# A change to a kernel

A Trainium2 kernel in raw Bass. Each change is traced through the code before it is run; then its result is given, and at the end why.

## The inputs

From the reference program:

~~~python
kernel_name = 'mk_macaron_d1_jaxref_r8_9536fc'
_drawn_inputs = setup_inputs
def setup_inputs(seed: int=0):
    np.random.seed(seed)
    _w = jnp.asarray
    def _L0_attn_setup():
        import jax, jax.numpy as jnp
        import numpy as np
        B, T, D, S = (8, 512, 256, 128)
        def _layernorm(x, gamma, beta, eps=1e-05):
            mu = jnp.mean(x, axis=-1, keepdims=True)
            var = jnp.var(x, axis=-1, keepdims=True)
            return (x - mu) * jax.lax.rsqrt(var + eps) * gamma + beta
        key = jax.random.key(seed)
        ks = jax.random.split(key, 9)
        sd = 0.02
        return {'x': jax.random.normal(ks[0], (B, T, D), dtype=jnp.float32), 'gamma': jnp.ones((D,), dtype=jnp.float32), 'beta': jnp.zeros((D,), dtype=jnp.float32), 'W_in': jax.random.normal(ks[1], (D, 3 * S), dtype=jnp.float32) * sd, 'b_in': jnp.zeros((3 * S,), dtype=jnp.float32), 'W_out': jax.random.normal(ks[2], (S, D), dtype=jnp.float32) * sd, 'b_out': jnp.zeros((D,), dtype=jnp.float32), 'W_skip': jax.random.normal(ks[3], (D, D), dtype=jnp.float32) * sd, 'b_skip': jnp.zeros((D,), dtype=jnp.float32)}
    _L0_attn_in = _L0_attn_setup()
    def _L0_ffn_setup():
        import jax, jax.numpy as jnp
        import numpy as np
        import math
        N_EMBD = 256
        N_HEAD = 16
        HEAD_DIM = N_EMBD // N_HEAD
        B, T = (2, 256)
        key = jax.random.key(seed)
        k1, k2, k3 = jax.random.split(key, 3)
        x = jax.random.normal(k1, (B, T, N_EMBD), dtype=jnp.float32)
        W_gate = jax.random.normal(k2, (N_HEAD, N_EMBD), dtype=jnp.float32) * 0.02
        W_qkv = jax.random.normal(k3, (3 * N_EMBD, N_EMBD), dtype=jnp.float32) * 0.02
        return {'x': x, 'W_gate': W_gate, 'W_qkv': W_qkv}
    _L0_ffn_in = _L0_ffn_setup()
    _d = {'L0_attn_x': _L0_attn_in['x'], 'L0_attn_gamma': _L0_attn_in['gamma'], 'L0_attn_beta': _L0_attn_in['beta'], 'L0_attn_W_in': _L0_attn_in['W_in'], 'L0_attn_b_in': _L0_attn_in['b_in'], 'L0_attn_W_out': _L0_attn_in['W_out'], 'L0_attn_b_out': _L0_attn_in['b_out'], 'L0_attn_W_skip': _L0_attn_in['W_skip'], 'L0_attn_b_skip': _L0_attn_in['b_skip'], 'L0_ffn_W_gate': _L0_ffn_in['W_gate'], 'L0_ffn_W_qkv': _L0_ffn_in['W_qkv']}
    _x0 = _d['L0_attn_x']
    _d['L0_attn_x'] = jax.random.normal(jax.random.fold_in(jax.random.key(seed), 1), (1, 2048, 256), dtype=_x0.dtype)
    del _x0
    return _d
def setup_inputs(seed=0):
    import zlib
    import numpy as np
    out = dict(_drawn_inputs(seed))
    spreads = {'L0_attn_gamma': (1.0, 0.6),
     'L0_attn_beta': (0.0, 0.8),
     'L0_attn_b_in': (0.0, 0.8),
     'L0_attn_b_out': (0.0, 0.1),
     'L0_attn_b_skip': (0.0, 0.1)}
    factors = {'L0_attn_W_in': 3.771,
     'L0_attn_W_out': 3.696,
     'L0_ffn_W_gate': 4.967,
     'L0_ffn_W_qkv': 4.142}
    for name, (base, spread) in spreads.items():
        noise = np.random.default_rng([zlib.crc32(name.encode()), seed]).standard_normal(out[name].shape)
        drawn = base * np.exp(spread * noise) if base else spread * noise
        out[name] = jnp.asarray(drawn.astype(out[name].dtype))
    for name, factor in factors.items():
        out[name] = (out[name] * factor).astype(out[name].dtype)
    return out
~~~

## The kernel

This version passes the check below. Parts that the changes do not touch are left out, as marked.

~~~python
import concourse.bass as bass
from concourse import mybir
from contextlib import ExitStack
T = 2048
D = 256
H = 16
HD = D // H
S = 128
P = 128
EPS = 1e-5
NT = T // P
QW = 512
NCH = T // QW
TC = QW // P
GH = 4
NG = H // GH
UW = GH * QW
DC = D // P
VW = 32
RING = 3
NB = 3
LAG = 2
WARM_UP = 5
SCALE = 1.0 / HD ** 0.5
NEG = -1e30
LOWEST = -3e38
Q_PART = (0, 0, 1, 1, 2, 0)
K_PART = (0, 1, 0, 1, 0, 2)
KQ = HD * len(Q_PART)
KM = KQ + 2
def key_tiles(c):
    return TC * (c + 1)
def key_tile(c, j):
    return (TC * c + j, j) if j < TC else (j - TC, 0)
UNITS = [(0, c, g) for c in range(NCH) for g in range(NG)] \
    + [(1, c, g) for c in (1, 2, 3, 0) for g in range(NG)]
STEPS = [(u, j) for u, (_, c, _) in enumerate(UNITS) for j in range(key_tiles(c))]
FIRST = [next(s for s, (v, _) in enumerate(STEPS) if v == u) for u in range(len(UNITS))]
LAST = [max(s for s, (v, _) in enumerate(STEPS) if v == u) for u in range(len(UNITS))]
def max_banks(c):
    banks = [("diag", [(hh, i, (TC * c + i) * P, P, P * hh, 1) for hh in range(GH)]) for i in range(TC)]
    banks.append(("part", [(hh, 1, c * QW, P, P * hh, 0) for hh in range(GH)]))
    for h0 in (0, 2):
        banks.append(("part", [(hh, 2, c * QW, 2 * P, 2 * P * (hh - h0), 0) for hh in (h0, h0 + 1)]))
    for hh in range(GH):
        banks.append(("part", [(hh, 3, c * QW, 3 * P, 0, 0)]))
    for cc in range(c):
        for hh in range(GH):
            for i in range(TC):
                banks.append(("part", [(hh, i, cc * QW, QW, 0, 2 + cc)]))
    return banks
BANKS = [max_banks(c) for c in range(NCH)]
def prepare(l, c):
    return [("stats", l, c), ("norm", l, c), ("turn", l, c, 0), ("turn", l, c, 1), ("q", l, c, 0), ("gate", l, c),
            ("split", l, c, 0), ("pick", l, c), ("kv", l, c, 0), ("q", l, c, 1), ("qout", l, c, 0),
            ("choose", l, c, 0), ("kv", l, c, 1), ("split", l, c, 1), ("choose", l, c, 1),
            ("qin", l, c, 0), ("kv", l, c, 2), ("qout", l, c, 1), ("choose", l, c, 2),
            ("kv", l, c, 3), ("choose", l, c, 3), ("kpack", l, c), ("qin", l, c, 1), ("krest", l, c), ("keys", l, c)]
def branch(c):
    return [("stats", 2, c), ("norm", 2, c), ("turn", 2, c, 0), ("turn", 2, c, 1), ("gates", c, 0), ("gates", c, 2),
            ("gates", c, 1), ("scan", c), ("skip", c, 0), ("skip", c, 1), ("rec", c, 0), ("rec", c, 1), ("add", c)]
FIRST_WORK = [("weights", r) for r in range(6)] + [("wgate",)] + prepare(0, 0)
SIDE_WORK = [(-1, 9, prepare(0, 1)), (9, 11, [("bias",)]), (11, 30, prepare(0, 2)), (30, 60, prepare(0, 3)),
             (60, 75, branch(0)), (75, 95, prepare(1, 0)), (95, 110, branch(1)), (110, 130, prepare(1, 1)),
             (130, 145, branch(2)), (145, 165, prepare(1, 2)), (165, 185, branch(3)), (185, 215, prepare(1, 3))]
SIDE = [(a + (b - a) * n / len(work), e) for a, b, work in SIDE_WORK for n, e in enumerate(work)]
SIDE_KINDS = {e[0] for e in FIRST_WORK} | {e[0] for _, e in SIDE}
LENGTH = {
    "weights": (300, [("ACT", 400)]), "wgate": (150, [("ACT", 200)]), "bias": (400, [("DVE", 200)]),
    "stats": (0, [("DVE", 2200), ("POOL", 1500)]), "norm": (0, [("ACT", 2300)]), "turn": (400, [("ACT", 600)]),
    "gate": (2200, [("DVE", 500), ("ACT", 250)]), "pick": (0, [("DVE", 1500)]),
    "kv": (1720, [("DVE", 700)]), "choose": (0, [("DVE", 1050)]), "q": (1720, [("ACT", 600), ("DVE", 700)]),
    "split": (0, [("ACT", 650), ("POOL", 1200)]), "qout": (0, []), "qin": (0, []),
    "kpack": (0, [("ACT", 700), ("POOL", 350)]), "krest": (0, [("ACT", 350), ("POOL", 350)]),
    "keys": (300, [("ACT", 600)]), "gates": (1720, [("ACT", 700)]), "scan": (0, [("DVE", 1300), ("POOL", 1300)]),
    "skip": (1720, [("ACT", 1000)]), "rec": (900, [("DVE", 700)]), "add": (0, [("POOL", 2400)]),
# ... lines 77 to 79 left out
RINGED = {"weights", "wgate", "bias", "turn", "gate", "kv", "q", "keys", "gates", "skip", "rec", "fin", "row", "max"}
# ... lines 81 to 96 left out
def max_work():
    work = []
    for u, (_, c, _) in enumerate(UNITS):
        for n in range(len(BANKS[c])):
            work.append(("max", u, n))
            if n == 1 and u:
                work.append(("row", u - 1))
        work.append(("join", u))
    return work + [("row", len(UNITS) - 1)]
def lengths(e):
# ... lines 107 to 111 left out
        u, j = STEPS[e[1]]
        return 250 + 1.67 * (QW - P * key_tile(UNITS[u][1], j)[1]), []
    if e[0] == "max":
        kind, pieces = BANKS[UNITS[e[1]][1]][e[2]]
        cols = sum(p[3] for p in pieces)
        return 0.42 * cols + (215 if kind == "diag" else 0) + 12 * len(pieces), [("DVE", 90 + 1.05 * cols)]
    return LENGTH[e[0]]
def weave():
    at = dict(PE=0.0, ACT=0.0, DVE=0.0, POOL=0.0)
    ended, banks, order = {}, [], []
    side_end = [0.0]
    def start(e):
        t = banks[-RING] if e[0] in RINGED and len(banks) >= RING else 0.0
        if e[0] == "qk":
            s, hp = e[1:]
            u, j = STEPS[s]
            if j == 0:
                if ("row", u) not in ended:
                    return None
                t = max(t, ended["row", u] + 2500)
            return max(t, ended["qk", s - 1, hp]) if s else t
        if e[0] == "pv":
            u, j = STEPS[e[1]]
            t = max(t, ended["qk", e[1], 1] + (900 if j < TC else 0))
            return max(t, ended["oev", u - 1]) if u and j == 0 else t
        if e[0] == "fin":
            return max(t, ended["oev", e[1]])
        if e[0] in ("max", "row"):
            l, c, g = UNITS[e[1]]
            if ("keys", l, c) not in ended or ("qin", l, c, g // 2) not in ended:
                return None
            t = max(t, ended["keys", l, c], ended["qin", l, c, g // 2] + 9000)
            return max(t, ended["join", e[1]]) if e[0] == "row" else t
        if e[0] == "stats" and e[1]:
            before = ("add", e[2]) if e[1] == 1 else ("fin", NG * e[2] + NG - 1)
            return max(t, ended[before]) if before in ended else None
        if e[0] == "qin":
            t = max(t, ended["qout", e[1], e[2], e[3]] + 4500)
        if e[0] in SIDE_KINDS and e[0] not in ("kv", "q", "skip", "qin"):
            t = max(t, side_end[0])
        return t
    def place(e):
        pe, then = lengths(e)
        t = start(e)
        if pe:
            t = at["PE"] = max(at["PE"], t) + pe
        for engine, took in then:
            t = at[engine] = max(at[engine], t + 150) + took
        ended[e] = t
        if e[0] in RINGED:
            banks.append(t)
        if e[0] in SIDE_KINDS and e[0] not in ("qout", "qin"):
            side_end[0] = t
        order.append(e)
    for e in FIRST_WORK:
        place(e)
    main, maxima, side = main_work(), max_work(), list(SIDE)
# ... lines 169 to 183 left out
        elif e[0] == "qk":
            step = e[1]
        place(e)
    return order
ORDER = weave()
NO, RING_NO, KIND_COUNT = {}, {}, {}
for _e in ORDER:
# ... lines 191 to 194 left out
def read_by_scalar(e):
    return e[0] in ("weights", "wgate", "turn", "keys", "row", "skip") or (e[0] == "gates" and e[2] != 1)
FREED, _count = {}, {True: 0, False: 0}
# ... lines 198 to 200 left out
        FREED[_e] = _count[read_by_scalar(_e)]
RING_USERS = [_e for _e in ORDER if _e[0] in RINGED]
DIAGONAL = [j < TC for _, j in STEPS]
DIAGONAL_BEFORE = [sum(DIAGONAL[:s]) for s in range(len(STEPS))]
TURNS = [_e for _e in ORDER if _e[0] == "turn" and _e[3] == DC - 1]
def filled(e):
    return RING_NO[e] + 1
def prep_no(l, c):
    return NO["keys", l, c]
def unit_no(l, c, g):
    return UNITS.index((l, c, g))
def macaron_block(nc, x, gamma, beta, w_in, b_in, w_out, b_out, w_skip, b_skip, w_gate, w_qkv, out):
    f32, bf16 = mybir.dt.float32, mybir.dt.bfloat16
    ALU, ACT, AX = mybir.AluOpType, mybir.ActivationFunctionType, mybir.AxisListType.X
    q_scratch = nc.dram_tensor("q_scratch", (2 * NCH, 3, DC, P, QW), bf16, kind="Internal").ap()
    ctx = ExitStack()
    with ctx:
        def sb(name, shape, dt=f32):
            return ctx.enter_context(nc.sbuf_tensor(name, shape, dt))
        def pb(name, shape, dt=f32):
            return ctx.enter_context(nc.psum_tensor(name, shape, dt))
        def sem(name):
            return ctx.enter_context(nc.semaphore(name))
# ... lines 224 to 240 left out
        ident_b = sb("ident_b", [P, P], bf16)
        mask4 = sb("mask4", [P, GH, P], bf16)
# ... lines 243 to 251 left out
        shift = sb("shift", [P, TC])
# ... lines 253 to 265 left out
        kv = sb("kv", [P, TC, 2 * HD])
        k_rest = sb("k_rest", [P, TC, HD])
        k_rows = sb("k_rows", [P, TC, P], bf16)
        k_tl = sb("k_tl", [P, 2, T], bf16)
        v_l = sb("v_l", [P, 2, NT, VW])
        q_part = sb("q_part", [P, 3, DC, QW], bf16)
        q_rest = sb("q_rest", [P, DC, QW])
        q_t = sb("q_t", [P, NCH * NG * UW], bf16)
        mxp = sb("mxp", [P, GH * TC, NCH + 1])
        mxf = sb("mxf", [P, GH * TC])
        mx2 = sb("mx2", [P, 2 * GH * TC], bf16)
        m_row = sb("m_row", [2 * GH * TC, 2, P], bf16)
# ... lines 278 to 289 left out
        ps_s = [pb(f"ps_s{i}", [P, 2, QW]) for i in range(2)]
        ps_x = [pb(f"ps_x{i}", [P, QW]) for i in range(RING)]
        ps_o = pb("ps_o", [P, QW])
        def bank_of(e):
            return ps_x[RING_NO[e] % RING]
        def as_rows(bank):
            return bank[0:2 * GH * TC, 0:P // 2].bitcast(bf16)
# ... lines 297 to 301 left out
        s_qw = [sem(f"s_qw{b}") for b in range(DC)]
        s_qt = [[sem(f"s_qt{n}_{b}") for b in range(DC)] for n in range(2 * NCH)]
        s_md = [sem(f"s_md{i}") for i in range(2)]
        s_out = sem("s_out")
        s_fill = sem("s_fill")
        s_rd = sem("s_rd")
        s_ra = sem("s_ra")
# ... lines 309 to 315 left out
        s_c1 = sem("s_c1")
# ... lines 317 to 339 left out
        block = ctx.enter_context(nc.Block())
        def bands(c):
            return x_sb[:, TC * c:TC * c + TC, :]
        def unit_cols(c, g):
            return slice((NG * c + g) * UW, (NG * c + g + 1) * UW)
        def scores_done(u):
            return 2 * (LAST[u] + 1)
        @block.sync
        def _(sp):
            sp.dma_start(bands(0), x[0, 0:QW, :].rearrange("(t p) d -> p t d", p=P)).then_inc(s_xld[0], 16)
            for c in range(1, NCH):
                sp.dma_start(bands(c), x[0, c * QW:(c + 1) * QW, :].rearrange("(t p) d -> p t d", p=P))\
                    .then_inc(s_xld[c], 16)
            sp.dma_start(gamma_c[:, :], gamma.rearrange("(a p) -> p a", p=P),
                         allow_slow_non_contiguous=True).then_inc(s_wcol, 16)
            sp.dma_start(beta_c[:, :], beta.rearrange("(a p) -> p a", p=P),
                         allow_slow_non_contiguous=True).then_inc(s_wcol, 16)
            sp.dma_start(b_in_c[:, :], b_in.rearrange("(a p) -> p a", p=P),
                         allow_slow_non_contiguous=True).then_inc(s_wcol, 16)
            sp.dma_start(w_in_sb[:, :, :], w_in.rearrange("(a p) e -> p a e", p=P)).then_inc(s_wbr, 16)
            sp.dma_start(w_skip_sb[:, :, :], w_skip.rearrange("(a p) e -> p a e", p=P)).then_inc(s_wbr, 16)
            sp.dma_start(w_out_sb[:, :], w_out).then_inc(s_wbr, 16)
            sp.dma_start(b_out_r[:, :], b_out.partition_broadcast(P)).then_inc(s_wrow, 16)
            sp.dma_start(b_skip_r[:, :], b_skip.partition_broadcast(P)).then_inc(s_wrow, 16)
            for e in ORDER:
                if e[0] == "qout":
                    _, l, c, b = e
                    n = prep_no(l, c)
                    sp.wait_ge(s_q3, NO["split", l, c, b] + 1)
                    sp.dma_start(q_scratch[n, :, b].rearrange("a p t -> p a t"), q_part[:, :, b, :])\
                        .then_inc(s_qw[b], 16)
                elif e[0] == "qin":
                    _, l, c, b = e
                    n = prep_no(l, c)
                    half_w = UW * NG // DC
                    o = c * UW * NG + b * half_w
                    sp.wait_ge(s_qw[b], 16 * (n + 1))
                    if l:
                        sp.wait_ge(s_qk, scores_done(unit_no(0, c, 2 * b + 1)))
                    for r, part in enumerate(Q_PART):
                        sp.dma_start(
                            q_t[HD * r:HD * r + HD, o:o + half_w].rearrange("p (h t) -> p h t", t=QW),
                            q_scratch[n, part, b].rearrange("(h d) t -> d h t", d=HD),
                        ).then_inc(s_qt[n][b], 16)
                elif e[0] == "row":
                    l, c, g = UNITS[e[1]]
                    sp.wait_ge(s_ra, FREED[e])
                    if l:
                        sp.wait_ge(s_qk, scores_done(unit_no(0, c, g)))
                    sp.dma_start(q_t[KQ:KM, unit_cols(c, g)], m_row[:, e[1] % 2, :]).then_inc(s_md[e[1] % 2], 16)
                elif e[0] == "out":
                    c = e[1]
                    sp.wait_ge(s_xa, unit_no(1, c, NG - 1) + 1)
                    sp.dma_start(out[0, c * QW:(c + 1) * QW, :].rearrange("(t p) d -> p t d", p=P),
                                 bands(c)).then_inc(s_out, 16)
            sp.wait_ge(s_out, 16 * NCH)
        @block.gpsimd
        def _(pool):
            g_ = nc.gpsimd
            n_own = [0]
            def own(ins):
                n_own[0] += 1
                ins.then_inc(s_pch, 1)
                pool.wait_ge(s_pch, n_own[0])
# ... lines 404 to 408 left out
            def constants():
# ... lines 410 to 416 left out
                own(g_.memset(mask4[:, :, :], 0.0))
                g_.affine_select(out=mask4[:, :, :], in_=mask4[:, :, :], compare_op=ALU.is_ge, fill=NEG,
                                 base=0, pattern=[[0, GH], [-1, P]], channel_multiplier=1)
                g_.memset(mxp[:, :, :], LOWEST)
                g_.memset(v_l[:, :, :, HD:HD + 1], 2.0)
                own(g_.memset(v_l[:, :, :, HD + 1:VW], 0.0))
                g_.sem_inc(s_const, 1)
            def stats_of(e):
                _, l, c = e
                k = NO[e]
                pool.wait_ge(s_var, k + 1)
                if k:
                    pool.wait_ge(s_ln, k)
                own(g_.tensor_scalar(var[:, :], mv[:, :, 1], EPS, None, ALU.add))
                if l == 2:
                    own(g_.tensor_tensor(r1[:, :], var[:, :], half[:, 0:TC], op=ALU.pow))
                    own(g_.tensor_tensor(var2[:, :], r1[:, :], r1[:, :], op=ALU.mult))
                    own(g_.tensor_tensor(var2[:, :], var2[:, :], mv[:, :, 1], op=ALU.mult))
                    own(g_.tensor_scalar(var2[:, :], var2[:, :], EPS, None, ALU.add))
                    g_.tensor_tensor(s1[:, :], var2[:, :], half[:, TC:2 * TC], op=ALU.pow)
                    own(g_.tensor_tensor(r2[:, :], var2[:, :], half[:, 0:TC], op=ALU.pow))
                    own(g_.tensor_tensor(rstd[:, :], r1[:, :], r2[:, :], op=ALU.mult))
                else:
                    own(g_.tensor_tensor(rstd[:, :], var[:, :], half[:, 0:TC], op=ALU.pow))
                own(g_.tensor_tensor(shift[:, :], mv[:, :, 0], rstd[:, :], op=ALU.mult))
                g_.tensor_scalar(shift[:, :], shift[:, :], -1.0, None, ALU.mult).then_inc(s_std, 1)
            def attention(e):
                if e[0] == "qk":
                    _, s, hp = e
                    v, j = STEPS[s]
                    if j < TC:
                        pool.wait_ge(s_exp, 2 * s + hp + 1)
                        pr = probs[:, s % NB, 2 * hp:2 * hp + 2, P * j:P * j + P]
                        g_.affine_select(out=pr, in_=pr, compare_op=ALU.is_ge, fill=0.0, base=0,
                                         pattern=[[0, 2], [1, P]], channel_multiplier=-1).then_inc(s_msk, 1)
                elif e[0] == "fin":
                    l, c, g = UNITS[e[1]]
                    pool.wait_ge(s_rd, FREED[e])
                    xs = x_sb[:, TC * c:TC * c + TC, g * GH * HD:(g + 1) * GH * HD]
                    g_.tensor_tensor(xs, xs, y_att[:, :, :].rearrange("p (i h) d -> p i (h d)", h=GH),
                                     op=ALU.add).then_inc(s_xa, 1)
            def preparation(e):
                kind, l, c = e[0], e[1], e[2]
                n = prep_no(l, c)
                if kind == "split":
                    b = e[3]
                    pool.wait_ge(s_q2, NO[e] + 1)
                    g_.tensor_tensor(q_part[:, 2, b, :], q_rest[:, b, :], q_part[:, 1, b, :],
                                     op=ALU.subtract).then_inc(s_q3, 1)
                elif kind == "kpack":
                    pool.wait_ge(s_k1, n + 1)
                    if n:
                        pool.wait_ge(s_krow, n)
                    g_.tensor_tensor(k_rest[:, :, :], kv[:, :, 0:HD], k_rows[:, :, 0:HD], op=ALU.subtract)\
                        .then_inc(s_kr, 1)
                elif kind == "krest":
                    pool.wait_ge(s_kr, n + 1)
                    pool.wait_ge(s_k2, n + 1)
                    g_.tensor_tensor(k_rows[:, :, KQ - HD:KQ], k_rest[:, :, :], k_rows[:, :, HD:2 * HD],
                                     op=ALU.subtract).then_inc(s_krow, 1)
# ... lines 477 to 526 left out
        def _(act):
# ... lines 528 to 530 left out
            def norm(e):
                k = NO[e]
                act.wait_ge(s_std, k + 1)
                if k:
                    act.wait_ge(s_fill, filled(TURNS[k - 1]))
                _, l, c = e
                for t in range(TC):
                    last = a_.activation(u[:, t, :], x_sb[:, TC * c + t, :], ACT.Identity,
                                         scale=rstd[:, t:t + 1], bias=shift[:, t:t + 1])
                last.then_inc(s_ln, 1)
            def evict(e):
# ... lines 542 to 547 left out
                elif e[0] == "wgate":
                    a_.activation(wg_t[:, :, :], bank[:, 0:DC * H].rearrange("p (a h) -> p a h", a=DC), ACT.Copy)\
                        .then_inc(s_ra, 1)
                elif e[0] == "turn":
                    dst = u2t if e[1] == 2 else ut
                    a_.activation(dst[:, e[3], :], bank[:, :], ACT.Copy).then_inc(s_ra, 1)
                elif e[0] == "keys":
                    _, l, c = e
                    a_.activation(k_tl[:, l, c * QW:(c + 1) * QW], bank[:, 0:QW // 2].bitcast(bf16), ACT.Copy)\
                        .then_inc(s_ra, 1)
                elif e[0] == "row":
                    v = e[1]
                    if v >= 2:
                        act.wait_ge(s_md[v % 2], 16 * (v // 2))
                    a_.activation(m_row[:, v % 2, :], as_rows(bank), ACT.Copy).then_inc(s_ra, 1)
            def preparation(e):
                kind, l, c = e[0], e[1], e[2]
                n = prep_no(l, c)
                if kind == "gate":
                    act.wait_ge(s_rd, FREED[e])
                    a_.activation(ge[:, :, :], gd[:, :, :], ACT.Exp).then_inc(s_ge, 1)
                elif kind == "q":
                    b = e[3]
                    act.wait_ge(s_fill, filled(e))
                    if n:
                        act.wait_ge(s_qw[b], 16 * n)
                    a_.activation(q_part[:, 0, b, :], bank_of(e)[:, :], ACT.Copy).then_inc(s_q1, 1)
                elif kind == "split":
                    b = e[3]
                    act.wait_ge(s_rd, FREED["q", l, c, b])
                    a_.activation(q_part[:, 1, b, :], q_rest[:, b, :], ACT.Copy).then_inc(s_q2, 1)
                elif kind == "kpack":
                    act.wait_ge(s_kv, n + 1)
                    if n == 0:
                        act.wait_ge(s_const, 1)
                    else:
                        act.wait_ge(s_fill, filled(RING_USERS[max(RING_NO[p] for p in RING_NO
                                                                  if p[0] == "keys" and NO[p] == n - 1)]))
                    a_.activation(v_l[:, l, TC * c:TC * c + TC, 0:HD], kv[:, :, HD:2 * HD], ACT.Copy)
                    rows = k_rows[:, :, 0:KQ].rearrange("p t (g a d) -> p t g a d", g=3, a=2)
                    a_.activation(rows[:, :, :, 0, :], kv[:, :, 0:HD].unsqueeze(2).to_broadcast([P, TC, 3, HD]),
                                  ACT.Copy).then_inc(s_k1, 1)
                elif kind == "krest":
                    act.wait_ge(s_kr, n + 1)
                    rows = k_rows[:, :, 0:KQ].rearrange("p t (g a d) -> p t g a d", g=3, a=2)
                    a_.activation(rows[:, :, 0:2, 1, :], k_rest[:, :, :].unsqueeze(2).to_broadcast([P, TC, 2, HD]),
                                  ACT.Copy).then_inc(s_k2, 1)
# ... lines 595 to 615 left out
            def attention(e):
                if e[0] == "qk":
                    _, s, hp = e
                    v, j = STEPS[s]
                    i = key_tile(UNITS[v][1], j)[1]
                    act.wait_ge(s_qk, 2 * s + hp + 1)
                    if hp == 0 and s >= NB:
                        act.wait_ge(s_pv, s - NB + 1)
                    a_.activation(probs[:, s % NB, 2 * hp:2 * hp + 2, P * i:QW],
                                  ps_s[hp][:, :, P * i:QW], ACT.Exp, scale=SCALE).then_inc(s_exp, 1)
                elif e[0] == "oev":
                    v = e[1]
                    act.wait_ge(s_pv, LAST[v] + 1)
                    if v:
                        act.wait_ge(s_fill, filled(("fin", v - 1)))
                    a_.activation(o_sb[:, :], ps_o[:, :], ACT.Copy).then_inc(s_oe, 1)
# ... lines 632 to 643 left out
        def _(dve):
            v_ = nc.vector
            n_own = [0]
            def own(ins):
                n_own[0] += 1
                ins.then_inc(s_dch, 1)
                dve.wait_ge(s_dch, n_own[0])
            def stats_of(e):
                _, l, c = e
                k = NO[e]
                if l == 0:
                    dve.wait_ge(s_xld[c], 16)
                elif l == 1:
                    dve.wait_ge(s_x2, c + 1)
                else:
                    dve.wait_ge(s_xa, unit_no(0, c, NG - 1) + 1)
                for t in range(TC):
                    last = v_.bn_stats(stats[:, t, :], x_sb[:, TC * c + t, :])
                own(last)
                if k:
                    dve.wait_ge(s_std, k)
                for t in range(TC):
                    last = v_.bn_aggr(mv[:, t, :], stats[:, t, :])
                last.then_inc(s_var, 1)
            def preparation(e):
# ... lines 669 to 713 left out
                elif kind == "q":
# ... lines 715 to 717 left out
                        dve.wait_ge(s_q3, NO[e] - 1)
                    v_.tensor_tensor(q_rest[:, b, :], bank_of(e)[:, :], q_part[:, 0, b, :],
                                     op=ALU.subtract).then_inc(s_rd, 1)
            mxp_h = mxp[:, :, :].rearrange("p (h i) s -> p h i s", h=GH)
            def maxima(e):
                v = e[1]
                if e[0] == "max":
                    pieces = BANKS[UNITS[v][1]][e[2]][1]
                    hh, i, _, w, _, slot = pieces[0]
                    heads = len(pieces)
                    dve.wait_ge(s_fill, filled(e))
                    v_.tensor_reduce(mxp_h[:, hh:hh + heads, i, slot],
                                     bank_of(e)[:, 0:heads * w].rearrange("p (h k) -> p h k", k=w),
                                     axis=AX, op=ALU.max).then_inc(s_rd, 1)
                else:
                    c = UNITS[v][1]
                    dve.wait_ge(s_rd, FREED["max", v, len(BANKS[c]) - 1])
                    if v:
                        dve.wait_ge(s_fill, filled(("row", v - 1)))
                    v_.tensor_reduce(mx2[:, 0:GH * TC], mxp[:, :, 0:c + 2], axis=AX, op=ALU.max)
                    v_.tensor_reduce(mxf[:, :], mxp[:, :, 0:c + 2], axis=AX, op=ALU.max).then_inc(s_c1, 1)
                    dve.wait_ge(s_c1, v + 1)
                    v_.tensor_tensor(mx2[:, GH * TC:], mxf[:, :], mx2[:, 0:GH * TC], op=ALU.subtract)\
                        .then_inc(s_mx, 1)
                    dve.wait_ge(s_mx, v + 1)
            def finish(e):
                v = e[1]
                o = bank_of(e)[:, :].rearrange("p (g x) -> p g x", x=VW)
                dve.wait_ge(s_fill, filled(e))
                v_.reciprocal(rec[:, :], o[:, :, HD]).then_inc(s_rc, 1)
                dve.wait_ge(s_rc, v + 1)
                if v:
                    dve.wait_ge(s_xa, v)
                v_.tensor_tensor(y_att[:, :, :], o[:, :, 0:HD],
                                 rec[:, :].unsqueeze(2).to_broadcast([P, GH * TC, HD]), op=ALU.mult)\
                    .then_inc(s_rd, 1)
# ... lines 754 to 792 left out
        def _(pe):
# ... lines 794 to 798 left out
            def bank_free(e):
                if RING_NO[e] >= RING:
                    past = RING_USERS[RING_NO[e] - RING]
                    pe.wait_ge(s_ra if read_by_scalar(past) else s_rd, FREED[past])
                return bank_of(e)
            def loading(e):
                if NO[e] == 0:
                    pe.wait_ge(s_wqkv, 32)
                bank = bank_free(e)
                for dc in range(DC):
                    if e[0] == "weights":
                        last = tr(bank[:, dc * P:(dc + 1) * P], wqkv_n[:, e[1], dc * P:(dc + 1) * P], ident[:, :])
                    else:
                        last = tr(bank[:, dc * H:(dc + 1) * H], wg_n[:, dc * P:(dc + 1) * P], ident[0:H, 0:H])
                last.then_inc(s_fill, 1)
            def turn(e):
                _, l, c, dc = e
                pe.wait_ge(s_ln, NO["norm", l, c] + 1)
                bank = bank_free(e)
                for t in range(TC):
                    last = tr(bank[:, t * P:(t + 1) * P], u[:, t, dc * P:(dc + 1) * P], ident[:, :])
                last.then_inc(s_fill, 1)
            def preparation(e):
                kind, l, c = e[0], e[1], e[2]
                bank = bank_free(e)
                if kind in ("gate", "kv", "q"):
                    pe.wait_ge(s_ra, max(FREED["turn", l, c, 1], FREED["wgate",]))
                if kind == "gate":
                    for t in range(TC):
                        for dc in range(DC):
                            last = mm(bank[:, t * H:(t + 1) * H], ut[:, dc, t * P:(t + 1) * P], wg_t[:, dc, :],
                                      start=dc == 0, stop=dc == DC - 1)
                elif kind == "kv":
                    t = e[3]
                    for dc in range(DC):
                        last = mm(bank[:, :], ut[:, dc, t * P:(t + 1) * P], wqkv_t[:, dc, D:3 * D],
                                  start=dc == 0, stop=dc == DC - 1)
                elif kind == "q":
                    b = e[3]
                    for dc in range(DC):
                        last = mm(bank[:, :], wqkv_t[:, dc, b * P:(b + 1) * P], ut[:, dc, :],
                                  start=dc == 0, stop=dc == DC - 1)
                else:
                    pe.wait_ge(s_krow, prep_no(l, c) + 1)
                    keys = bank[:, 0:QW // 2].bitcast(bf16)
                    for t in range(TC):
                        last = tr(keys[:, t * P:(t + 1) * P], k_rows[:, t, :], ident_b[:, :])
                last.then_inc(s_fill, 1)
            def recurrence(e):
# ... lines 848 to 870 left out
                else:
                    _, c, i = e
                    pe.wait_ge(s_yr, c + 1)
                    for t in range(2):
                        q0 = (2 * i + t) * P
                        last = mm(bank[:, t * D:(t + 1) * D], y_rec[:, q0:q0 + P], w_out_sb[:, :],
                                  start=True, stop=True)
                last.then_inc(s_fill, 1)
            def maxima(e):
                v = e[1]
                l, c, g = UNITS[v]
                bank = bank_free(e)
                if e[0] == "row":
                    pe.wait_ge(s_mx, v + 1)
                    tr(as_rows(bank), mx2[:, :], ident_b[:, :]).then_inc(s_fill, 1)
                    return
                if e[2] == 0:
                    pe.wait_ge(s_qt[prep_no(l, c)][g // 2], 16 * len(Q_PART))
                    pe.wait_ge(s_ra, FREED["keys", l, c])
                kind, pieces = BANKS[c][e[2]]
                diagonal = kind == "diag"
                if diagonal:
                    mm(bank[:, :], ident_b[:, :], mask4[:, :, :].rearrange("p h k -> p (h k)"),
                       start=True, stop=False)
                for hh, i, key, w, col, _ in pieces:
                    q0 = (NG * c + g) * UW + hh * QW + i * P
                    last = mm(bank[:, col:col + w], q_t[0:KQ, q0:q0 + P], k_tl[0:KQ, l, key:key + w],
                              start=not diagonal, stop=not diagonal or hh == GH - 1)
                last.then_inc(s_fill, 1)
            def attention(e):
                if e[0] == "fin":
                    bank = bank_free(e)
                    pe.wait_ge(s_oe, e[1] + 1)
                    for i in range(TC):
                        last = tr(bank[:, i * P:(i + 1) * P], o_sb[:, i * P:(i + 1) * P], ident[:, :])
                    last.then_inc(s_fill, 1)
                    return
                s = e[1]
                v, j = STEPS[s]
                l, c, g = UNITS[v]
                kt, i = key_tile(c, j)
                if e[0] == "qk":
                    hp = e[2]
                    if s:
                        pe.wait_ge(s_exp, 2 * (s - 1) + hp + 1)
                    if j == 0 and hp == 0:
                        pe.wait_ge(s_md[v % 2], 16 * (v // 2 + 1))
                    for hh in range(2):
                        q0 = (NG * c + g) * UW + (2 * hp + hh) * QW + P * i
                        last = mm(ps_s[hp][:, hh, P * i:QW], k_tl[0:KM, l, kt * P:(kt + 1) * P],
                                  q_t[0:KM, q0:q0 + QW - P * i], start=True, stop=True)
                    last.then_inc(s_qk, 1)
                else:
                    pe.wait_ge(s_exp, 2 * s + 2)
                    if DIAGONAL[s]:
                        pe.wait_ge(s_msk, 2 * DIAGONAL_BEFORE[s] + 2)
                    if j == 0 and v:
                        pe.wait_ge(s_oe, v)
                    for hh in range(GH):
                        last = mm(ps_o[VW * hh:VW * hh + VW, P * i:QW], v_l[:, l, kt, :],
                                  probs[:, s % NB, hh, P * i:QW], start=j == 0, stop=j == key_tiles(c) - 1)
                    last.then_inc(s_pv, 1)
# ... lines 933 to 945 left out
_INS = ['L0_attn_x', 'L0_attn_gamma', 'L0_attn_beta', 'L0_attn_W_in', 'L0_attn_b_in', 'L0_attn_W_out',
        'L0_attn_b_out', 'L0_attn_W_skip', 'L0_attn_b_skip', 'L0_ffn_W_gate', 'L0_ffn_W_qkv']
_OUTS = [((1, T, D), 'float32')]
def kernel(**inputs):
# ... lines 950 to 955 left out
    for name in _INS:
        a = _np.ascontiguousarray(inputs[name])
        arrays[f"in_{name}_dram"] = a
        args.append(nc.dram_tensor(f"in_{name}_dram", a.shape, _mybir.dt.from_np(a.dtype), kind="ExternalInput").ap())
    for i, (shape, dtype) in enumerate(_OUTS):
        dt = _mybir.dt.from_np(_np.dtype(dtype))
        args.append(nc.dram_tensor(f"out_{i}_dram", shape, dt, kind="ExternalOutput").ap())
# ... lines 963 to 967 left out
~~~

## The check

Each version is built for the chip and then run in the instruction-level simulator with its race detector on. The run must end, and the outputs must be finite and agree with the reference within bounds. A version can fail by a data race, a semaphore race, a deadlock, NaN or inf, wrong values, a read of memory that it has not written, or a refusal by the build. The simulator fills memory that was never written with NaN and refuses most reads of bytes that still belong to an earlier tile. The race detector takes semaphore waits and drains, with what follows from them, as order. Queue order serves between TensorE's matmuls and transposes, except in the row-tile case below; on another engine it does not order a compute instruction's write after an earlier compute instruction's read, whatever the distance. It also counts as data races, when nothing orders them, two engines on one PSUM bank and 32-partition quadrant, reads included; two matmuls from different row tiles of one tiling mode into one bank and quadrant; and two Pool instructions in which different Q7 cores both read or both write the same 16 partitions, the cores being counted from each operand's start partition. A wait on an engine's compute instruction covers its earlier compute instructions. Most reads of SBUF or PSUM bytes last written under another tensor's name are refused, padding included.

## Change 1, to the kernel above

~~~diff
--- before.py
+++ after.py
@@ -28,6 +28,10 @@
 K_PART = (0, 1, 0, 1, 0, 2)
 KQ = HD * len(Q_PART)
 KM = KQ + 2
+KX = 4 * HD
+EVEN = dict(maxima=slice(0, KX), rest=slice(KX, KQ), shift=slice(KQ, KM), all=slice(0, KM))
+ODD = dict(maxima=slice(KX, P), rest=slice(P // 4, KX), shift=slice(0, 2), all=slice(0, P))
+ROWS = (EVEN, ODD)
 def key_tiles(c):
     return TC * (c + 1)
 def key_tile(c, j):
@@ -38,16 +42,24 @@
 FIRST = [next(s for s, (v, _) in enumerate(STEPS) if v == u) for u in range(len(UNITS))]
 LAST = [max(s for s, (v, _) in enumerate(STEPS) if v == u) for u in range(len(UNITS))]
 def max_banks(c):
-    banks = [("diag", [(hh, i, (TC * c + i) * P, P, P * hh, 1) for hh in range(GH)]) for i in range(TC)]
-    banks.append(("part", [(hh, 1, c * QW, P, P * hh, 0) for hh in range(GH)]))
-    for h0 in (0, 2):
-        banks.append(("part", [(hh, 2, c * QW, 2 * P, 2 * P * (hh - h0), 0) for hh in (h0, h0 + 1)]))
-    for hh in range(GH):
-        banks.append(("part", [(hh, 3, c * QW, 3 * P, 0, 0)]))
+    banks = []
+    def pair(kind, slot, heads, tiles, w):
+        for par in range(2):
+            hs = [hh for hh in heads if hh % 2 == par]
+            at = [(hh, i, first) for hh in hs for i, first in tiles]
+            banks.append((kind, slot, hs, [i for i, _ in tiles], w,
+                          [(hh, i, first, w * n) for n, (hh, i, first) in enumerate(at)]))
+    k0 = c * QW
+    every = range(GH)
+    for i in (0, 2):
+        pair("diag", 2, every, [(i, k0 + i * P), (i + 1, k0 + (i + 1) * P)], P)
+    pair("part", 0, every, [(1, k0), (3, k0)], P)
+    pair("part", 1, every, [(2, k0)], 2 * P)
+    pair("part", 1, every, [(3, k0 + P)], 2 * P)
     for cc in range(c):
-        for hh in range(GH):
-            for i in range(TC):
-                banks.append(("part", [(hh, i, cc * QW, QW, 0, 2 + cc)]))
+        for i in range(TC):
+            for h0 in (0, 2):
+                pair("part", 3 + cc, (h0, h0 + 1), [(i, cc * QW)], QW)
     return banks
 BANKS = [max_banks(c) for c in range(NCH)]
 def prepare(l, c):
@@ -55,7 +67,8 @@
             ("split", l, c, 0), ("pick", l, c), ("kv", l, c, 0), ("q", l, c, 1), ("qout", l, c, 0),
             ("choose", l, c, 0), ("kv", l, c, 1), ("split", l, c, 1), ("choose", l, c, 1),
             ("qin", l, c, 0), ("kv", l, c, 2), ("qout", l, c, 1), ("choose", l, c, 2),
-            ("kv", l, c, 3), ("choose", l, c, 3), ("kpack", l, c), ("qin", l, c, 1), ("krest", l, c), ("keys", l, c)]
+            ("kv", l, c, 3), ("choose", l, c, 3), ("kpack", l, c), ("qin", l, c, 1), ("krest", l, c), ("keys", l, c),
+            ("kcopy", l, c)]
 def branch(c):
     return [("stats", 2, c), ("norm", 2, c), ("turn", 2, c, 0), ("turn", 2, c, 1), ("gates", c, 0), ("gates", c, 2),
             ("gates", c, 1), ("scan", c), ("skip", c, 0), ("skip", c, 1), ("rec", c, 0), ("rec", c, 1), ("add", c)]
@@ -70,7 +83,7 @@
     "stats": (0, [("DVE", 2200), ("POOL", 1500)]), "norm": (0, [("ACT", 2300)]), "turn": (400, [("ACT", 600)]),
     "gate": (2200, [("DVE", 500), ("ACT", 250)]), "pick": (0, [("DVE", 1500)]),
     "kv": (1720, [("DVE", 700)]), "choose": (0, [("DVE", 1050)]), "q": (1720, [("ACT", 600), ("DVE", 700)]),
-    "split": (0, [("ACT", 650), ("POOL", 1200)]), "qout": (0, []), "qin": (0, []),
+    "split": (0, [("ACT", 650), ("POOL", 1200)]), "qout": (0, []), "qin": (0, []), "kcopy": (0, []),
     "kpack": (0, [("ACT", 700), ("POOL", 350)]), "krest": (0, [("ACT", 350), ("POOL", 350)]),
     "keys": (300, [("ACT", 600)]), "gates": (1720, [("ACT", 700)]), "scan": (0, [("DVE", 1300), ("POOL", 1300)]),
     "skip": (1720, [("ACT", 1000)]), "rec": (900, [("DVE", 700)]), "add": (0, [("POOL", 2400)]),
@@ -97,9 +110,9 @@
 def max_work():
     work = []
     for u, (_, c, _) in enumerate(UNITS):
-        for n in range(len(BANKS[c])):
+        for n in range(0, len(BANKS[c]), 2):
             work.append(("max", u, n))
-            if n == 1 and u:
+            if n == 2 and u:
                 work.append(("row", u - 1))
         work.append(("join", u))
     return work + [("row", len(UNITS) - 1)]
@@ -112,9 +125,8 @@
         u, j = STEPS[e[1]]
         return 250 + 1.67 * (QW - P * key_tile(UNITS[u][1], j)[1]), []
     if e[0] == "max":
-        kind, pieces = BANKS[UNITS[e[1]][1]][e[2]]
-        cols = sum(p[3] for p in pieces)
-        return 0.42 * cols + (215 if kind == "diag" else 0) + 12 * len(pieces), [("DVE", 90 + 1.05 * cols)]
+        kind = BANKS[UNITS[e[1]][1]][e[2]][0]
+        return 150 + (250 if kind == "diag" else 0), [("DVE", 620)]
     return LENGTH[e[0]]
 def weave():
     at = dict(PE=0.0, ACT=0.0, DVE=0.0, POOL=0.0)
@@ -122,6 +134,8 @@
     side_end = [0.0]
     def start(e):
         t = banks[-RING] if e[0] in RINGED and len(banks) >= RING else 0.0
+        if e[0] == "max" and len(banks) >= RING:
+            t = banks[1 - RING]
         if e[0] == "qk":
             s, hp = e[1:]
             u, j = STEPS[s]
@@ -138,9 +152,9 @@
             return max(t, ended["oev", e[1]])
         if e[0] in ("max", "row"):
             l, c, g = UNITS[e[1]]
-            if ("keys", l, c) not in ended or ("qin", l, c, g // 2) not in ended:
+            if ("kcopy", l, c) not in ended or ("qin", l, c, g // 2) not in ended:
                 return None
-            t = max(t, ended["keys", l, c], ended["qin", l, c, g // 2] + 9000)
+            t = max(t, ended["kcopy", l, c] + 2500, ended["qin", l, c, g // 2] + 9000)
             return max(t, ended["join", e[1]]) if e[0] == "row" else t
         if e[0] == "stats" and e[1]:
             before = ("add", e[2]) if e[1] == 1 else ("fin", NG * e[2] + NG - 1)
@@ -160,7 +174,7 @@
         ended[e] = t
         if e[0] in RINGED:
             banks.append(t)
-        if e[0] in SIDE_KINDS and e[0] not in ("qout", "qin"):
+        if e[0] in SIDE_KINDS and e[0] not in ("qout", "qin", "kcopy"):
             side_end[0] = t
         order.append(e)
     for e in FIRST_WORK:
@@ -184,6 +198,8 @@
         elif e[0] == "qk":
             step = e[1]
         place(e)
+        if e[0] == "max":
+            place(("max", e[1], e[2] + 1))
     return order
 ORDER = weave()
 NO, RING_NO, KIND_COUNT = {}, {}, {}
@@ -271,7 +287,8 @@
         q_part = sb("q_part", [P, 3, DC, QW], bf16)
         q_rest = sb("q_rest", [P, DC, QW])
         q_t = sb("q_t", [P, NCH * NG * UW], bf16)
-        mxp = sb("mxp", [P, GH * TC, NCH + 1])
+        k_o = sb("k_o", [P, 2, T], bf16)
+        mxp = sb("mxp", [P, 2, GH // 2, TC, NCH + 2])
         mxf = sb("mxf", [P, GH * TC])
         mx2 = sb("mx2", [P, 2 * GH * TC], bf16)
         m_row = sb("m_row", [2 * GH * TC, 2, P], bf16)
@@ -302,6 +319,7 @@
         s_qw = [sem(f"s_qw{b}") for b in range(DC)]
         s_qt = [[sem(f"s_qt{n}_{b}") for b in range(DC)] for n in range(2 * NCH)]
         s_md = [sem(f"s_md{i}") for i in range(2)]
+        s_ko = sem("s_ko")
         s_out = sem("s_out")
         s_fill = sem("s_fill")
         s_rd = sem("s_rd")
@@ -340,8 +358,10 @@
         block = ctx.enter_context(nc.Block())
         def bands(c):
             return x_sb[:, TC * c:TC * c + TC, :]
-        def unit_cols(c, g):
-            return slice((NG * c + g) * UW, (NG * c + g + 1) * UW)
+        def q_col(c, g, hh):
+            return (((DC * c + g // 2) * 2 + hh % 2) * GH + (g % 2) * 2 + hh // 2) * QW
+        def k_side(par):
+            return k_o if par else k_tl
         def scores_done(u):
             return 2 * (LAST[u] + 1)
         @block.sync
@@ -371,22 +391,33 @@
                 elif e[0] == "qin":
                     _, l, c, b = e
                     n = prep_no(l, c)
-                    half_w = UW * NG // DC
-                    o = c * UW * NG + b * half_w
                     sp.wait_ge(s_qw[b], 16 * (n + 1))
                     if l:
                         sp.wait_ge(s_qk, scores_done(unit_no(0, c, 2 * b + 1)))
-                    for r, part in enumerate(Q_PART):
-                        sp.dma_start(
-                            q_t[HD * r:HD * r + HD, o:o + half_w].rearrange("p (h t) -> p h t", t=QW),
-                            q_scratch[n, part, b].rearrange("(h d) t -> d h t", d=HD),
-                        ).then_inc(s_qt[n][b], 16)
+                    for par in range(2):
+                        o = q_col(c, 2 * b, par)
+                        for r, part in enumerate(Q_PART):
+                            row = (ROWS[par]["maxima"].start if r < 4 else ROWS[par]["rest"].start - KX) + HD * r
+                            sp.dma_start(
+                                q_t[row:row + HD, o:o + GH * QW].rearrange("p (h t) -> p h t", t=QW),
+                                q_scratch[n, part, b].rearrange("(h o d) t -> o d h t", o=2, d=HD)[par],
+                            ).then_inc(s_qt[n][b], 16)
+                elif e[0] == "kcopy":
+                    _, l, c = e
+                    sp.wait_ge(s_ra, FREED["keys", l, c])
+                    for rows in ("maxima", "rest"):
+                        sp.dma_start(k_o[ODD[rows], l, c * QW:(c + 1) * QW], k_tl[EVEN[rows], l, c * QW:(c + 1) * QW])\
+                            .then_inc(s_ko, 16)
                 elif e[0] == "row":
                     l, c, g = UNITS[e[1]]
                     sp.wait_ge(s_ra, FREED[e])
                     if l:
                         sp.wait_ge(s_qk, scores_done(unit_no(0, c, g)))
-                    sp.dma_start(q_t[KQ:KM, unit_cols(c, g)], m_row[:, e[1] % 2, :]).then_inc(s_md[e[1] % 2], 16)
+                    for par in range(2):
+                        o = q_col(c, g, par)
+                        sp.dma_start(q_t[ROWS[par]["shift"], o:o + GH // 2 * QW],
+                                     m_row[GH * TC * par:GH * TC * par + GH * TC, e[1] % 2, :])\
+                            .then_inc(s_md[e[1] % 2], 16)
                 elif e[0] == "out":
                     c = e[1]
                     sp.wait_ge(s_xa, unit_no(1, c, NG - 1) + 1)
@@ -417,8 +448,10 @@
                 own(g_.memset(mask4[:, :, :], 0.0))
                 g_.affine_select(out=mask4[:, :, :], in_=mask4[:, :, :], compare_op=ALU.is_ge, fill=NEG,
                                  base=0, pattern=[[0, GH], [-1, P]], channel_multiplier=1)
-                g_.memset(mxp[:, :, :], LOWEST)
+                g_.memset(mxp[:, :, :, :, :], LOWEST)
                 g_.memset(v_l[:, :, :, HD:HD + 1], 2.0)
+                own(g_.memset(k_o[0:P // 4, :, :], 0.0))
+                g_.memset(k_o[0:2, :, :], -1.0)
                 own(g_.memset(v_l[:, :, :, HD + 1:VW], 0.0))
                 g_.sem_inc(s_const, 1)
             def stats_of(e):
@@ -558,7 +591,7 @@
                 elif e[0] == "row":
                     v = e[1]
                     if v >= 2:
-                        act.wait_ge(s_md[v % 2], 16 * (v // 2))
+                        act.wait_ge(s_md[v % 2], 32 * (v // 2))
                     a_.activation(m_row[:, v % 2, :], as_rows(bank), ACT.Copy).then_inc(s_ra, 1)
             def preparation(e):
                 kind, l, c = e[0], e[1], e[2]
@@ -718,26 +751,28 @@
                         dve.wait_ge(s_q3, NO[e] - 1)
                     v_.tensor_tensor(q_rest[:, b, :], bank_of(e)[:, :], q_part[:, 0, b, :],
                                      op=ALU.subtract).then_inc(s_rd, 1)
-            mxp_h = mxp[:, :, :].rearrange("p (h i) s -> p h i s", h=GH)
+            mx2_p = mx2[:, :].rearrange("p (o a x) -> p o a x", o=2, a=2)
+            mxf_p = mxf[:, :].rearrange("p (o x) -> p o x", o=2)
             def maxima(e):
                 v = e[1]
                 if e[0] == "max":
-                    pieces = BANKS[UNITS[v][1]][e[2]][1]
-                    hh, i, _, w, _, slot = pieces[0]
-                    heads = len(pieces)
+                    _, slot, heads, tiles, w, _ = BANKS[UNITS[v][1]][e[2]]
+                    h0, h1 = heads[0] // 2, heads[-1] // 2 + 1
+                    i_step = tiles[-1] - tiles[0] or 1
                     dve.wait_ge(s_fill, filled(e))
-                    v_.tensor_reduce(mxp_h[:, hh:hh + heads, i, slot],
-                                     bank_of(e)[:, 0:heads * w].rearrange("p (h k) -> p h k", k=w),
+                    v_.tensor_reduce(mxp[:, heads[0] % 2, h0:h1, tiles[0]:tiles[-1] + 1:i_step, slot],
+                                     bank_of(e)[:, :].rearrange("p (h i k) -> p h i k", i=len(tiles), k=w),
                                      axis=AX, op=ALU.max).then_inc(s_rd, 1)
                 else:
                     c = UNITS[v][1]
                     dve.wait_ge(s_rd, FREED["max", v, len(BANKS[c]) - 1])
                     if v:
                         dve.wait_ge(s_fill, filled(("row", v - 1)))
-                    v_.tensor_reduce(mx2[:, 0:GH * TC], mxp[:, :, 0:c + 2], axis=AX, op=ALU.max)
-                    v_.tensor_reduce(mxf[:, :], mxp[:, :, 0:c + 2], axis=AX, op=ALU.max).then_inc(s_c1, 1)
+                    slots = mxp[:, :, :, :, 0:c + 3].rearrange("p o h i s -> p o (h i) s")
+                    v_.tensor_reduce(mx2_p[:, :, 0, :], slots, axis=AX, op=ALU.max)
+                    v_.tensor_reduce(mxf_p, slots, axis=AX, op=ALU.max).then_inc(s_c1, 1)
                     dve.wait_ge(s_c1, v + 1)
-                    v_.tensor_tensor(mx2[:, GH * TC:], mxf[:, :], mx2[:, 0:GH * TC], op=ALU.subtract)\
+                    v_.tensor_tensor(mx2_p[:, :, 1, :], mxf_p, mx2_p[:, :, 0, :], op=ALU.subtract)\
                         .then_inc(s_mx, 1)
                     dve.wait_ge(s_mx, v + 1)
             def finish(e):
@@ -879,24 +914,38 @@
             def maxima(e):
                 v = e[1]
                 l, c, g = UNITS[v]
+                if e[0] == "max" and e[2] % 2:
+                    return
                 bank = bank_free(e)
                 if e[0] == "row":
                     pe.wait_ge(s_mx, v + 1)
                     tr(as_rows(bank), mx2[:, :], ident_b[:, :]).then_inc(s_fill, 1)
                     return
+                pair = [e, ("max", v, e[2] + 1)]
+                second = bank_free(pair[1])
                 if e[2] == 0:
-                    pe.wait_ge(s_qt[prep_no(l, c)][g // 2], 16 * len(Q_PART))
+                    n = prep_no(l, c)
+                    pe.wait_ge(s_qt[n][g // 2], 2 * 16 * len(Q_PART))
                     pe.wait_ge(s_ra, FREED["keys", l, c])
-                kind, pieces = BANKS[c][e[2]]
+                    pe.wait_ge(s_ko, 32 * (n + 1))
+                kind, _, heads, _, w, pieces = BANKS[c][e[2]]
                 diagonal = kind == "diag"
                 if diagonal:
-                    mm(bank[:, :], ident_b[:, :], mask4[:, :, :].rearrange("p h k -> p (h k)"),
-                       start=True, stop=False)
-                for hh, i, key, w, col, _ in pieces:
-                    q0 = (NG * c + g) * UW + hh * QW + i * P
-                    last = mm(bank[:, col:col + w], q_t[0:KQ, q0:q0 + P], k_tl[0:KQ, l, key:key + w],
-                              start=not diagonal, stop=not diagonal or hh == GH - 1)
-                last.then_inc(s_fill, 1)
+                    for tile in (bank, second):
+                        mm(tile[:, :], ident_b[:, :], mask4[:, :, :].rearrange("p h k -> p (h k)"),
+                           start=True, stop=False)
+                count = len(pieces)
+                for n in range(count):
+                    hh, i, key, col = pieces[n]
+                    q0 = q_col(c, g, hh) + i * P
+                    even = mm(bank[:, col:col + w], q_t[EVEN["maxima"], q0:q0 + P], k_tl[EVEN["maxima"], l, key:key + w],
+                              start=not diagonal, stop=not diagonal or n == count - 1)
+                    hh, i, key, col = BANKS[c][e[2] + 1][5][n]
+                    q0 = q_col(c, g, hh) + i * P
+                    odd = mm(second[:, col:col + w], q_t[ODD["maxima"], q0:q0 + P], k_o[ODD["maxima"], l, key:key + w],
+                             start=not diagonal, stop=not diagonal or n == count - 1)
+                even.then_inc(s_fill, 1)
+                odd.then_inc(s_fill, 1)
             def attention(e):
                 if e[0] == "fin":
                     bank = bank_free(e)
@@ -914,11 +963,11 @@
                     if s:
                         pe.wait_ge(s_exp, 2 * (s - 1) + hp + 1)
                     if j == 0 and hp == 0:
-                        pe.wait_ge(s_md[v % 2], 16 * (v // 2 + 1))
+                        pe.wait_ge(s_md[v % 2], 32 * (v // 2 + 1))
                     for hh in range(2):
-                        q0 = (NG * c + g) * UW + (2 * hp + hh) * QW + P * i
-                        last = mm(ps_s[hp][:, hh, P * i:QW], k_tl[0:KM, l, kt * P:(kt + 1) * P],
-                                  q_t[0:KM, q0:q0 + QW - P * i], start=True, stop=True)
+                        q0, rows = q_col(c, g, hh) + P * i, ROWS[hh]["all"]
+                        last = mm(ps_s[hp][:, hh, P * i:QW], k_side(hh)[rows, l, kt * P:(kt + 1) * P],
+                                  q_t[rows, q0 + hp * QW:q0 + (hp + 1) * QW - P * i], start=True, stop=True)
                     last.then_inc(s_qk, 1)
                 else:
                     pe.wait_ge(s_exp, 2 * s + 2)
~~~

### Trace

1. The diff in order.
   - `KX`, `EVEN`, `ODD`, `ROWS`: row layouts for even and odd heads.
   - `max_banks`: banks in parity pairs, slots 0..c+2.
   - `prepare`, `LENGTH`, `weave`: a `kcopy` event; a second `max` placed directly after the first.
   - `k_o` [128, 2, 2048] bf16 is new, `mxp` is reshaped, and `s_ko` is new.
   - `q_col` and `k_side` replace `unit_cols`.
   - SP: `qin` becomes 12 DMAs, `kcopy` 2 and `row` 2.
   - Pool: memsets on `k_o`.
   - ACT: the `s_md` threshold is 32.
   - DVE: `maxima` uses the new views.
   - PE: paired maxima, and `qk` takes its rows by parity.

2. Constants. HD=16, KQ=96, KM=98, KX=64. EVEN is maxima 0:64, rest 64:96, shift 96:98, all 0:98. ODD is maxima 64:128, rest 32:64, shift 0:2, all 0:128. The odd side's named parts cover 0:2 and 32:128, while `all` covers 0:128. Rows 2:32 remain to be accounted for on both operands.

3. `max_banks`, c=0. The diag pair with tiles (0,1) and heads [0,2] has four pieces of 128 at columns 0, 128, 256, 384, so 512 in all. Tiles (1,3) at w=128 also give four pieces; w=256 gives two. For i=3, slot 0 takes key tile 0, slot 1 takes tiles 1 and 2, and slot 2 takes the diagonal: complete. For c=3, the slots of the `cc` loop run 3..5 and `mxp` has NCH+2=6. The slice `tiles[0]:tiles[-1]+1:i_step` for (1,3) is 1:4:2, two entries. `0:c + 3` includes every slot written, and unwritten ones hold `LOWEST`. Coverage agrees.

4. Is the second bank of a pair safe? `place(("max", e[1], e[2] + 1))` gives adjacent ring numbers, so two different banks of three. PE calls `bank_free` for both. Even matmuls use rows 0:64 and odd ones 64:128, different row tiles, but they write `bank` and `second`, which are separate tensors. On increment order, the Trainium skill's TensorE page says matmuls finish in program order, so the even `s_fill` increment precedes the odd one. DVE waits `filled(e)` for each bank. The mask matmul opens each diagonal bank with `start=True`, and the pieces add with `start=False`. No conflict appears here.

5. `q_col` against `qin`. For b=0, par=1, the start is (0·2+1)·4·512 = 2048, width 2048. The source view `(h o d) t -> o d h t` picks heads 1, 3, 5, 7. For g=1, hh=3, `q_col` gives (1·4+2+1)·512 = 3584, which is the fourth block, head 7. Correct. Rows for par=1: r=0..3 start at 64, 80, 96, 112; r=4 at 32-64+64=32; r=5 at 48. `s_qt` reaches 12·16=192, and PE waits 2·16·6=192.

6. `row`. `mx2_p` orders columns as parity, hi/lo, (h i), so `m_row` rows 16·par..16·par+15 are 2 by 8 rows of 128, that is 2×1024 elements. The destination is `q_t[ROWS[par]["shift"], o:o + 1024]`, two rows. `s_md` gains 32 per unit; PE waits 32·(v//2+1) and ACT waits 32·(v//2). For v=2, ACT waits 32, which is unit 0's two DMAs. Balanced.

7. `kcopy`. SP waits `FREED["keys", l, c]` on `s_ra`, then copies k_tl 0:64 to k_o 64:128 and 64:96 to 32:64. Sizes match. `s_ko` is shared, so can a later copy fill an earlier wait? For n=0, keys of (0,1) come near step 8, while unit 0's maxima, and their `s_ko` wait of 32, precede step 0. Unit 4 begins at step 16, before the (0,2) keys near 29; unit 16 begins at 160, before the (1,2) keys near 163. Unit (1,0)'s wait of 160 follows unit (1,1)'s wait of 192. Part of `weave` is left out, but these printed positions show no early meeting.

8. Pool memsets. `own(g_.memset(k_o[0:P // 4, :, :], 0.0))` completes before `g_.memset(k_o[0:2, :, :], -1.0)`. The following `own` on `v_l` covers both before `s_const`. After them k_o rows 0:2 hold -1, 2:32 hold 0, and 32:128 come from `kcopy`. The key operand is fully written.

9. Is the query operand fully written? In `qk` with hh=1, `rows` is `ODD["all"]`, 0:128, and the moving operand is `q_t[rows, ...]` on an odd block. For unit 0, step 0, hp=0, q0 = 2048 and the columns are 2048:2560. The writers there are the six `qin` DMAs (rows 64:128 and 32:64) and the `row` DMA (rows 0:2). Nothing printed writes rows 2:32. The even block ends at column 2048, so its DMAs on rows 0:96 do not reach these columns.

10. Could a zero in `k_o` close this? Rows 2:32 of `k_o` are 0, but the matmul still reads q_t there. Those bytes are NaN, and 0·NaN is NaN. Zero keys neither avoid the read nor cancel its value. Part of `constants` is left out. The old operand was `q_t[0:KM]`, rows 0:98, all filled by DMA, so the old code needed no fill of `q_t`; the diff adds one for `k_o` only. The printed lines show no writer of `q_t` rows 2:32 on odd columns. Layer 1 rewrites the same rows, so the gap stays.

11. Space. `k_o` adds 8 KiB per partition and `mxp` 64 bytes. Some allocations are left out, so no total can be formed.

12. Weighing. Maxima read only rows 64:128 on the odd side, so they run cleanly. The first odd-head `qk` matmul, at step 0, reads 30 partitions of `q_t` that no printed line writes, on every schedule. No other candidate is met earlier. The forecast is a read of never-written memory; NaN in the scores and then in the output is the nearest rival label.

Verdict before the run: it reads memory that it has not written, or goes out of bounds (chance of passing: 5 in 100).

### Result

The version read memory that it had not written, or went out of bounds.

~~~text
RuntimeError: Attempt to read data for sbuf tensor q_t (id: 55) accessed memory that's partially uninitialized
~~~

## Trying a fix

Step 9 found it: the message's `q_t` is the moving operand of the odd-head `qk` matmul, and "partially uninitialized" fits rows 2:32 among `ODD["all"]`, 0:128. A finite fill must precede the `row` DMA, which writes rows 0:2 afterwards. `constants` does that once for both layers.

~~~diff
--- before.py
+++ after.py
@@ -453,4 +453,5 @@
                 own(g_.memset(k_o[0:P // 4, :, :], 0.0))
                 g_.memset(k_o[0:2, :, :], -1.0)
+                g_.memset(q_t[0:P // 4, :].rearrange("p (n o x) -> p n o x", o=2, x=GH * QW)[:, :, 1, :], 0.0)
                 own(g_.memset(v_l[:, :, :, HD + 1:VW], 0.0))
                 g_.sem_inc(s_const, 1)
~~~

The view holds 8 odd blocks of 2048 columns, so rows 2:32 become zero and meet zero keys. The later `own` covers the memset before `s_const`; ACT waits for that in the first `kpack`, ahead of every `row` DMA, and the odd `qin` rows start at 32. No space or semaphore count changes. The remaining risk is a fault hidden so far, chiefly the two `s_fill` increments from different row tiles, or an order in left-out lines. Chance of passing: 80 in 100.

The patched version passed the check.

The run confirms that zeroed rows 2:32 in the odd blocks satisfy the check; the patched version was not run on a chip. The patch cures the fault: the odd `qk` reads written zeros. It keeps the change whole and adds no semaphore, but work behind `s_const` now also follows this memset. The feared clash of the two `s_fill` increments did not show. The printed code shows no further place to mend.

## Why change 1 failed

A matmul reads every row of its moving operand, so each needs a writer, even where the stationary rows are zero. The check's statement gives the rule: a read of never-written memory fails.

Before the change, `q_t[0:KM]` was rows 0:98, all filled by DMA.

On a chip, finite leftovers times zero keys add nothing, while leftover NaN or Inf bits would spoil the scores; this was not run.

The trace in hindsight. The forecast was right. Step 9 decided it by listing the writers of an odd block against `ODD["all"]`; step 10 ruled out the zeroed `k_o` as a cover. Recounted: 192 for `s_qt`, 32 per unit for `s_md`, `s_ko` waits of 160 and 192, 8 KiB for `k_o` and 64 bytes more for `mxp` all agree.

Step 7 leaned on `weave` and step 10 on `constants`, both partly left out; the message and the patched version, which passed, bear out that no hidden line fills those rows of `q_t`. The patched version keeps the paired banks, the `row` split and the shared `s_ko`, so the simulator accepts them there; that settles nothing about the chip.

To carry over. When a change spreads a matmul's contraction rows and leaves padding between them, list the writers of each padded row in both operands; zeros in one operand do not make the other's unwritten rows readable.
